# A change to a kernel

A Trainium2 kernel in raw Bass. Each change is traced through the code before it is run; then its result is given, and at the end why.

## The inputs

From the reference program:

~~~python
kernel_name = 'mk_lm_tower_d1_tok_ids768_r4_17db94'
~~~

The reference program's inputs, by name, type and shape:

~~~text
x: int32 [16, 512]
L0_tok_wte: float32 [50257, 192]
L0_tok_W_proj: float32 [512, 192]
L0_tok_ln_w: float32 [192]
L0_tok_ln_b: float32 [192]
L0_tok_W_val: float32 [512, 192]
L0_tok_W_out: float32 [192, 512]
L0_tok_trace0: float32 [8, 64, 64]
L0_attn_w_qkv: float32 [192, 576]
L0_attn_w_out: float32 [192, 192]
L0_ffn_w_fc: float32 [768, 192]
L0_ffn_b_fc: float32 [768]
L0_ffn_w_proj: float32 [192, 768]
L0_ffn_b_proj: float32 [192]
L0_ffn_alpha_e: float32 [3]
L0_ffn_alpha_r: float32 [3]
~~~

## The kernel

This version passes the check below. Parts that the changes do not touch are left out, as marked.

~~~python
from contextlib import ExitStack
import numpy as np
import concourse.bass as bass
from concourse import mybir
F32 = mybir.dt.float32
BF16 = mybir.dt.bfloat16
F32R = mybir.dt.float32r
I32 = mybir.dt.int32
ACT = mybir.ActivationFunctionType
ALU = mybir.AluOpType
AX_X = mybir.AxisListType.X
P = 128
B, S, D = 16, 512, 192
C = D // 2
CH = 8
TS = S // CH
LAG = 2
NG = TS // 4
NR = NG // 2
TH, TD = 8, 64
NH, HD = 12, 16
NT = S // P
HID, HC = 768, 6
EPS = 1e-5
DECAY = 0.99
UPDATE = 0.1 / (B * (S - LAG))
SCALE = float(D) ** -0.5
EMBED = [96, 144, 192]
RATIO = [2, 3, 4]
QPARTS = [0, 0, 1, 0, 1, 2]
KPARTS = [0, 1, 0, 2, 1, 0]
ST = 6 * HD
MAXIMA = NH * NT
STEPS = 24
LATE_MAX_AT = 0
H0_AT = (1, 2)
KEYS_AT = (3, 4)
NORM_AT = (5, 6)
PROJECT_AT = (8, 10, 11, 12)
LAST_SUMS_AT = 9
SUMS_AT = (13, 21)
HEADS_AT = (14, 15)
OUT_AT = (16, 19)
EARLY_MAX_AT = 17
VALUES_AT = (6, 10, 14, 18, 22)
LAST_VALUES_AT = 1
MAX_AT = [(int(s != KEYS_AT[0]), int(s in VALUES_AT + (LAST_VALUES_AT,)), int(s in VALUES_AT + (LAST_VALUES_AT,)),
           int(s in H0_AT + PROJECT_AT + OUT_AT), int(s in PROJECT_AT + (SUMS_AT[1] - 2,))) for s in range(STEPS)]
assert sum(sum(counts) for counts in MAX_AT) == MAXIMA
MAX_ALONE = [(0, 0, 0, 2, 2) if s in PROJECT_AT else (0, 0, 0, 0, 16 * (abs(s - EARLY_MAX_AT) == 1))
             for s in range(STEPS)]
LOTS = [(0, 8), (8, NH)]
W0_USES = [(0, 0), (1, 1), (2, 2), (3, 0), (4, 1)]
W0_PIECES = [(0, 0, 0, 0, 96), (0, 96, 1, 0, 32), (1, 0, 1, 32, 64), (1, 64, 0, 0, 64), (2, 0, 0, 64, 32),
             (2, 32, 1, 0, 96), (3, 0, 0, 0, 96), (3, 96, 1, 0, 32), (4, 0, 1, 32, 64)]
MIX_STEPS = 17 + 9 + 1
def wait(eng, sem, value):
    if not (isinstance(value, int) and value <= 0):
        eng.wait_ge(sem, value)
def wait_apart(eng, sem, value, passed):
    wait(eng, sem, value)
    if not isinstance(value, int):
        eng.sem_inc(passed, 1)
def tower(nc, ids, wte, wpT, wvT, wpN, woT, t0T, lnw, lnb, wqk, wout, w0T, bfc, w1T, bproj,
          al_e, al_r, out):
    lnx_d = nc.dram_tensor("lnx_d", [B, C, 2, S], F32).ap()
    parts_d = nc.dram_tensor("parts_d", [3, 4 * C, S], BF16).ap()
    h0_d = nc.dram_tensor("h0_d", [B, P, NT * D], F32).ap()
    y_d = nc.dram_tensor("y_d", [B, P, NT * D], F32).ap()
    with ExitStack() as top:
        places = {}
        def sb(name, shape, dt, ctx=top):
            places[name] = -(-nc.sbuf_base // 32) * 32
            return ctx.enter_context(nc.sbuf_tensor(name, shape, dt))
        def sem(name):
            return top.enter_context(nc.semaphore(name))
        ps = top.enter_context(nc.psum_tensor("ps", [P, 8, 512], F32))
        ident = sb("ident", [P, P], F32)
        M = sb("M", [C, 2, D], F32)
# ... lines 80 to 87 left out
        wout_s = sb("wout_s", [C, 2, D], F32)
        half = sb("half", [P, 8], F32)
        lnxb = sb("lnxb", [C, 2, S], F32)
        ae = sb("ae", [P, 3], F32)
        ar = sb("ar", [P, 3], F32)
# ... lines 93 to 96 left out
        ema = sb("ema", [C, 9], F32)
        c0 = sb("c0", [C, 2, HID], F32)
        c1 = sb("c1", [P, HC, D], F32)
        c0b = sb("c0b", [P, HC], F32)
        c1b = sb("c1b", [P, D], F32)
        wide = sb("wide", [P, 2 * B * S], F32)
        passed = sem("passed")
        d_const = sem("d_const")
        d_ffn = sem("d_ffn")
        g_const = sem("g_const")
        g_mask = sem("g_mask")
        d_al = sem("d_al")
        v_mix = sem("v_mix")
        v_wqk = sem("v_wqk")
        p_w0 = sem("p_w0")
        d_x = sem("d_x")
        d_lnx = [sem(f"d_lnx{k}") for k in range(4)]
        chain = [0]
        def step(dve, ins):
            chain[0] += 1
            ins.then_inc(v_mix, 1)
            dve.wait_ge(v_mix, chain[0])
        def mix_start(dve):
            dve.wait_ge(d_al, 32)
            dve.wait_ge(g_mask, 12)
            for i in range(3):
                step(dve, dve.tensor_scalar(a[:, 3 * i:3 * i + 3], ar[:, :], ae[:, i:i + 1], None, ALU.mult))
            step(dve, dve.memset(c0[:, :, :], 0.0))
            step(dve, dve.memset(c1[:, :, :], 0.0))
            step(dve, dve.memset(c0b[:, :], 0.0))
            step(dve, dve.memset(c1b[:, :], 0.0))
            step(dve, dve.tensor_scalar(ema[:, :], a[0:C, :], em[:, 0:1], None, ALU.mult))
            for ij in range(9):
                step(dve, dve.tensor_scalar(hma[:, ij, :], hm[:, ij, :], a[:, ij:ij + 1], None, ALU.mult))
        def mix(dve, ij):
            i, j = ij // 3, ij % 3
            e, h = EMBED[i], RATIO[j] * EMBED[i]
            dve.tensor_scalar(c0[:, 0, 0:h], c0[:, 0, 0:h], a[0:C, ij:ij + 1], None, ALU.add)
            if i:
                upper = a[0:C, ij:ij + 1] if i == 2 else ema[:, ij:ij + 1]
                dve.tensor_scalar(c0[:, 1, 0:h], c0[:, 1, 0:h], upper, None, ALU.add)
            for k in range((h + P - 1) // P):
                dve.tensor_scalar(c1[:, k, 0:e], c1[:, k, 0:e], hma[:, ij, k:k + 1], None, ALU.add)
            dve.tensor_tensor(c0b[:, :], c0b[:, :], hma[:, ij, :], ALU.add)
            step(dve, dve.tensor_scalar(c1b[:, 0:e], c1b[:, 0:e], a[:, ij:ij + 1], None, ALU.add))
        def mix_end(dve):
            dve.wait_ge(d_ffn, 16 * 4)
            dve.tensor_tensor(w0[:, :, :], w0[:, :, :], c0[:, :, :], ALU.mult)
            dve.tensor_tensor(w1[:, :, :], w1[:, :, :], c1[:, :, :], ALU.mult)
            dve.tensor_tensor(b0[:, :], b0[:, :], c0b[:, :], ALU.mult)
            step(dve, dve.tensor_tensor(b1[:, :], b1[:, :], c1b[:, :], ALU.mult))
        with ExitStack() as ph:
            tok = sb("tok", [P, TS + LAG, D], F32, ph)
            xn = sb("xn", [P, 2, 4, D + 2], F32, ph)
            idx = sb("idx", [P, TS], I32, ph)
            keeps = sb("keeps", [P, B], F32, ph)
            keep = sb("keep", [P, 1], F32, ph)
            st = sb("st", [P, 8, 6], F32, ph)
            mv = [sb(f"mv{k}", [P, 8, 2], F32, ph) for k in range(2)]
            ve = [sb(f"ve{k}", [P, 8], F32, ph) for k in range(2)]
            rstd = [sb(f"rstd{k}", [P, 8], F32, ph) for k in range(2)]
            zero = sb("zero", [P, D], F32, ph)
            wqk_s = sb("wqk_s", [C, 2, 2 * D], F32, ph)
            wp = sb("wp", [C + 1, 2, TH * TD], F32, ph)
            wv = sb("wv", [C, 2, TH * TD], F32, ph)
            wpn = sb("wpn", [2 * TD, TH // 2, D], F32, ph)
            wo = sb("wo", [TD, TH, D], F32, ph)
            t0 = sb("t0", [TD, TH, TD], F32, ph)
            lw = sb("lw", [C, 2], F32, ph)
            lb = sb("lb", [C, 2], F32, ph)
            bcol = sb("bcol", [C, 2, C + 1], F32, ph)
            G = sb("G", [C + 1, 2, D], F32, ph)
            U = sb("U", [C, 2, TH * TD], F32, ph)
            trace = sb("trace", [TD, TH, TD], F32, ph)
            X = sb("X", [2 * TD, TH // 2, D], F32, ph)
            gath = [sem(f"gath{k}") for k in range(4)]
            d_tail = sem("d_tail")
            d_idx = sem("d_idx")
            v_st = sem("v_st")
            v_ag = sem("v_ag")
            v_var = sem("v_var")
            p_rstd = sem("p_rstd")
            v_xn = sem("v_xn")
            t_tr = sem("t_tr")
            a_ln = sem("a_ln")
            t_G = sem("t_G")
            v_ch = sem("v_ch")
            v_bcol = sem("v_bcol")
            t_bw = sem("t_bw")
            v_wp = sem("v_wp")
            t_m = sem("t_m")
            c_m = sem("c_m")
            lnx = wide[0:C, :].rearrange("p (c n) -> p c n", c=2)
            tr = [[ps[0:C, 2 * k + c, :].rearrange("p (t q) -> p t q", t=4) for c in range(2)] for k in range(2)]
            G_ps = [ps[0:C, 4, 0:D], ps[0:C + 1, 5, 0:D]]
            trace_ps = ps[0:TD, 6, :].rearrange("p (h q) -> p h q", h=TH)
            X_ps = ps[:, 0:TH // 2, 0:D]
            M_ps = ps[0:C, 4:6, 0:D]
            def tile_of(t):
                return tok[:, bass.ds(t, 1), :].rearrange("p o f -> p (o f)")
            block = ph.enter_context(nc.Block())
            @block.sync
            def _(sp):
                sp.dma_start(idx[:, :], ids).then_inc(d_idx, 16)
                for to, of in ((lw[:, :], lnw), (lb[:, :], lnb), (wp[0:C, :, :], wpT), (wv[:, :, :], wvT),
                               (wpn[:, :, :], wpN), (wo[:, :, :], woT), (t0[:, :, :], t0T), (wqk_s[:, :, :], wqk),
                               (wout_s[:, :, :], wout)):
                    sp.dma_start(to, of).then_inc(d_const, 16)
                for to, of in ((w0[:, :, :], w0T), (w1[:, :, :], w1T), (b0[:, :], bfc),
                               (b1[:, :], bproj.to_broadcast([P, D]))):
                    sp.dma_start(to, of).then_inc(d_ffn, 16)
                sp.dma_start(ae[:, :], al_e.to_broadcast([P, 3])).then_inc(d_al, 16)
                sp.dma_start(ar[:, :], al_r.to_broadcast([P, 3])).then_inc(d_al, 16)
                sp.wait_ge(gath[0], 64)
                sp.dma_start(tok[0:P - 1, TS:TS + LAG, :], tok[1:P, 0:LAG, :]).then_inc(d_tail, 16)
                sp.dma_start(tok[P - 1:P, TS:TS + LAG, :], tok[0:1, 0:LAG, :]).then_inc(d_tail, 16)
                sp.wait_ge(a_ln, 2 * NG)
                for b in range(B):
                    if b == B // 2:
                        sp.wait_ge(d_lnx[0], 64)
                        sp.dma_start(lnxb[:, :, 1:S], lnx_d[0, :, :, 0:S - 1]).then_inc(d_x, 16)
                    sp.dma_start(lnx_d[b, :, :, :], lnx[:, :, b * S:(b + 1) * S]).then_inc(d_lnx[b // 4], 16)
            @block.gpsimd
            def _(pool):
                pool.wait_ge(d_idx, 16)
                def gather(t, done):
                    pool.indirect_dma_start(out=tok[:, t, :], out_offset=None, in_=wte,
                                            in_offset=bass.IndirectOffsetOnAxis(ap=idx[:, t:t + 1], axis=0)
                                            ).then_inc(done, 16)
                for t in range(12):
                    gather(t, gath[t // 4])
                pool.memset(half[:, :], -0.5).then_inc(g_const, 1)
                pool.memset(ident[:, :], 0.0).then_inc(g_const, 1)
                pool.memset(keeps[:, :], 1.0).then_inc(g_const, 1)
                pool.memset(lnxb[:, :, 0:1], 0.0).then_inc(g_const, 1)
                pool.wait_ge(g_const, 4)
                pool.affine_select(out=ident[:, :], in_=ident[:, :], compare_op=ALU.not_equal, fill=1.0,
                                   base=0, pattern=[[-1, P]], channel_multiplier=1).then_inc(g_const, 1)
                pool.affine_select(out=keeps[:, :], in_=keeps[:, :], compare_op=ALU.not_equal, fill=0.0,
                                   base=-(CH - 1), pattern=[[-CH, B]], channel_multiplier=1).then_inc(g_const, 1)
                for r in range(NR):
                    for g in (2 * r + 3, 2 * r + 4):
                        if g < NG:
                            wait(pool, gath[g % 4], 64 * (g // 4))
                            for t in range(4 * g, 4 * (g + 1)):
                                gather(t, gath[g % 4])
                        if g % 2:
                            pool.wait_ge(v_var, r + 1)
                            pool.tensor_tensor(rstd[r % 2][:, :], ve[r % 2][:, :], half[:, :],
                                               ALU.pow).then_inc(p_rstd, 1)
                pool.memset(hm[:, :, :], 1.0).then_inc(g_mask, 1)
                pool.wait_ge(g_mask, 1)
                pool.memset(em[:, :], 1.0).then_inc(g_mask, 1)
                pool.wait_ge(g_mask, 2)
                pool.affine_select(out=em[:, :], in_=em[:, :], compare_op=ALU.is_ge, fill=0.0,
                                   base=EMBED[1] - C - 1, pattern=[[0, 1]], channel_multiplier=-1).then_inc(g_mask, 1)
                for ij in range(9):
                    pool.wait_ge(g_mask, 3 + ij)
                    pool.affine_select(out=hm[:, ij, :], in_=hm[:, ij, :], compare_op=ALU.is_ge, fill=0.0,
                                       base=RATIO[ij % 3] * EMBED[ij // 3] - 1, pattern=[[-P, HC]],
                                       channel_multiplier=-1).then_inc(g_mask, 1)
            @block.scalar
            def _(act):
                act.wait_ge(d_const, 16 * 9)
                with act.Fori(0, NG // 2) as it:
                    for k in range(2):
                        g = 2 * it + k
                        act.wait_ge(t_tr, g + 1)
                        for c in range(2):
                            view = lnx[:, c, :].rearrange("p (q t) -> p t q", t=TS)
                            act.activation(view[:, bass.ds(4 * g, 4), :], tr[k][c], ACT.Identity,
                                           scale=lw[:, c:c + 1], bias=lb[:, c:c + 1]).then_inc(a_ln, 1)
                act.wait_ge(t_m, 1)
                for i in range(2):
                    act.copy(G[0:C + i, i, :], G_ps[i]).then_inc(c_m, 1)
                act.wait_ge(t_m, 2)
                for i in range(2):
                    act.copy(U[:, i, :], ps[0:C, i, :]).then_inc(c_m, 1)
                act.wait_ge(t_m, 4)
                act.copy(X[:, :, :], X_ps).then_inc(c_m, 1)
                act.wait_ge(t_m, 5)
                act.copy(M[:, :, :], M_ps).then_inc(c_m, 1)
            @block.vector
            def _(dve):
                dve.memset(xn[:, :, :, D:D + 1], 1.0).then_inc(v_ch, 1)
                dve.memset(zero[:, :], 0.0).then_inc(v_ch, 1)
                dve.memset(bcol[:, :, :], 0.0).then_inc(v_ch, 1)
                dve.wait_ge(v_ch, 3)
                dve.wait_ge(d_const, 16 * 9)
                dve.tensor_copy(bcol[:, :, C:C + 1], lb[:, :].rearrange("p (c o) -> p c o", o=1)).then_inc(v_bcol, 1)
                dve.wait_ge(t_bw, 1)
                for c in range(2):
                    dve.tensor_scalar(wp[0:C, c, :], wp[0:C, c, :], lw[:, c:c + 1], None, ALU.mult).then_inc(v_wp, 1)
                dve.tensor_copy(wp[C:C + 1, 1, :], ps[C:C + 1, 6, :]).then_inc(v_wp, 1)
                dve.tensor_scalar(t0[:, :, :], t0[:, :, :], DECAY, None, ALU.mult).then_inc(v_wp, 1)
                dve.tensor_copy(wqk_hi[:, :, :], wqk_s[:, :, :]).then_inc(v_wqk, 1)
                dve.wait_ge(v_wqk, 1)
                dve.tensor_tensor(wqk_lo[:, :, :], wqk_s[:, :, :], wqk_hi[:, :, :].bitcast(F32),
                                  ALU.subtract).then_inc(v_wqk, 1)
                def statistics(r, k, it, i):
                    wait(dve, gath[2 * k + i], 64 * (it + 1))
                    for j in range(4):
                        dve.bn_stats(st[:, 4 * i + j, :], tile_of(8 * r + 4 * i + j)).then_inc(v_st, 1)
                def variances(r, k):
                    wait_apart(dve, v_st, 8 * r + 8, passed)
                    wait_apart(dve, v_xn, 8 * (r - 1), passed)
                    for j in range(8):
                        dve.bn_aggr(mv[k][:, j, :], st[:, j, :]).then_inc(v_ag, 1)
                    dve.wait_ge(v_ag, 8 * r + 8)
                    dve.tensor_scalar(ve[k][:, :], mv[k][:, :, 1], EPS, None, ALU.add).then_inc(v_var, 1)
                def normalise(r, k):
                    dve.wait_ge(p_rstd, r + 1)
                    for i in range(2):
                        dve.wait_ge(t_G, 2 * r + i + 1)
                        for j in range(4):
                            m = 4 * i + j
                            dve.tensor_scalar(xn[:, i, j, 0:D], tile_of(8 * r + m), mv[k][:, m, 0:1],
                                              rstd[k][:, m:m + 1], ALU.subtract, ALU.mult).then_inc(v_xn, 1)
                def pair(r, k, k_next, it_next):
                    statistics(r + 1, k_next, it_next, 0)
                    normalise(r, k)
                    statistics(r + 1, k_next, it_next, 1)
                    variances(r + 1, k_next)
                for i in range(2):
                    statistics(0, 0, 0, i)
                variances(0, 0)
                pair(0, 0, 1, 0)
                pair(1, 1, 0, 1)
                with dve.Fori(1, NR // 2 - 1) as it:
                    pair(2 * it, 0, 1, it)
                    pair(2 * it + 1, 1, 0, it + 1)
                pair(NR - 2, 0, 1, NR // 2 - 1)
                dve.wait_ge(g_const, 6)
                dve.tensor_reduce(keep[:, :], keeps[:, :], AX_X, ALU.min).then_inc(v_ch, 1)
                dve.wait_ge(v_ch, 4)
                dve.wait_ge(d_tail, 32)
                dve.tensor_scalar(tok[:, TS:TS + LAG, :], tok[:, TS:TS + LAG, :], keep[:, 0:1], None,
                                  ALU.mult).then_inc(v_ag, 4)
                normalise(NR - 1, 1)
                mix_start(dve)
                dve.wait_ge(t_m, 3)
                dve.scalar_tensor_tensor(out=trace[:, :, :], in0=trace_ps, scalar=UPDATE, in1=t0[:, :, :],
                                         op0=ALU.mult, op1=ALU.add).then_inc(c_m, 1)
                for ij in range(3):
                    mix(dve, ij)
            @block.tensor
            def _(pe):
                pe.wait_ge(v_bcol, 1)
                for c in range(2):
                    last = pe.matmul(ps[0:C + 1, 6, :], bcol[:, c, :], wp[0:C, c, :], start=(c == 0), stop=(c == 1))
                last.then_inc(t_bw, 1)
                pe.matmul(G_ps[0], zero[:, 0:C], zero[:, :], start=True, stop=False).then_inc(t_G, 1)
                pe.matmul(G_ps[1], zero[:, 0:C + 1], zero[:, :], start=True, stop=False).then_inc(t_G, 1)
                pe.wait_ge(g_const, 5)
                def group(g, k):
                    pe.wait_ge(v_xn, 4 * g + 4)
                    wait(pe, a_ln, 2 * (g - 1))
                    for c in range(2):
                        for j in range(4):
                            last = pe.transpose(tr[k][c][:, j, :], xn[:, k, j, c * C:(c + 1) * C], ident[:, :])
                    last.then_inc(t_tr, 1)
                    pe.wait_ge(v_ag, 4 * (g + 2))
                    for j in range(4):
                        later = tile_of(4 * g + j + LAG)
                        pe.matmul(G_ps[0], xn[:, k, j, 0:C], later, start=False, stop=False)
                        last = pe.matmul(G_ps[1], xn[:, k, j, C:D + 1], later, start=False, stop=False)
                    last.then_inc(t_G, 1)
                group(0, 0)
                group(1, 1)
                with pe.Fori(1, NG // 2) as it:
                    group(2 * it, 0)
                    group(2 * it + 1, 1)
# ... lines 369 to 371 left out
                pe.wait_ge(v_wp, 4)
                pe.wait_ge(a_ln, 2 * NG)
                for i in range(2):
                    for c in range(2):
# ... lines 376 to 416 left out
        E = wide[:, 0:16 * S].rearrange("p (u j i n) -> p u j i n", u=2, j=4, i=2)
# ... lines 418 to 420 left out
        ROWS = ST + 2
# ... lines 422 to 427 left out
        t_h0, a_h0 = sem("t_h0"), sem("a_h0")
# ... lines 429 to 445 left out
        mb = ps[:, 7, :]
        def tiles(room, k):
            return room[:, k * NT * D:(k + 1) * NT * D].rearrange("p (t e) -> p t e", t=NT)
        hin, yin = [tiles(rest_room, 0), tiles(wide, 0)], [tiles(rest_room, 1), tiles(wide, 1)]
        hs, fz = [tiles(x_room, 0), tiles(wide, 20)], tiles(x_room, 1)
# ... lines 451 to 454 left out
        def over(name, shape, dt, at):
            return nc.alloc_sbuf_tensor_at(name, shape, dt, offset=at)
# ... lines 457 to 479 left out
        def load_sums(sp, n, k):
            wait(sp, f_h, n - 1)
            for to, of in ((hin[k], h0_d), (yin[k], y_d)):
                sp.dma_start(to.rearrange("p t e -> p (t e)"),
                             of[bass.ds(n, 1), :, :].rearrange("o p m -> (o p) m")).then_inc(f_ld[k], 16)
        def ffn_variances(dve, n, k):
            dve.wait_ge(f_ld[k], 16 * (n - k) + 32)
            wait(dve, f_hb, NT * (n - 1))
            wait(dve, f_z, NT * n)
            dve.tensor_tensor(hs[k], hin[k], yin[k], ALU.add).then_inc(f_h, 1)
            dve.wait_ge(f_h, n + 1)
            for t in range(NT):
                dve.bn_stats(st3[:, t, :], hs[k][:, t, :]).then_inc(f_st, 1)
            wait_apart(dve, f_st, NT * n + NT, passed)
            for t in range(NT):
                dve.bn_aggr(mv3[:, t, :], st3[:, t, :]).then_inc(f_ag, 1)
            dve.wait_ge(f_ag, NT * n + NT)
            dve.tensor_scalar(ve3[:, :], mv3[:, :, 1], EPS, None, ALU.add).then_inc(f_var, 1)
        def ffn_deviations(pool, n):
            pool.wait_ge(f_var, n + 1)
            pool.tensor_tensor(rstd3[:, :], ve3[:, :], half[:, 0:NT], ALU.pow).then_inc(f_rstd, 1)
        def ffn_normalise(dve, n, k):
            dve.wait_ge(f_rstd, n + 1)
            wait(dve, f_zt, 2 * n)
            for t in range(NT):
                dve.tensor_scalar(fz[:, t, :], hs[k][:, t, :], mv3[:, t, 0:1], rstd3[:, t:t + 1],
                                  ALU.subtract, ALU.mult).then_inc(f_z, 1)
        def ffn_transpose(pe, n, c):
            width = (P, D - P)[c]
# ... lines 509 to 529 left out
        def _(sp):
            def load_x(n):
                wait_apart(sp, t_h0, 2 * n, passed)
                sp.dma_start(lnxb[:, :, 1:S], lnx_d[bass.ds(n, 1), :, :, 0:S - 1].rearrange("o p c t -> (o p) c t")
                             ).then_inc(d_x, 16)
            def store_h0(n):
                wait_apart(sp, a_h0, 2 * n + 2, passed)
                sp.dma_start(h0_d[bass.ds(n, 1), :, :].rearrange("o p m -> (o p) m"),
                             h0[:, :, :].rearrange("p t e -> p (t e)")).then_inc(d_h0, 16)
            def store_part(n, r):
                for g in range(3):
                    wait_apart(sp, d_st[g], 192 * n, passed)
                sp.wait_ge((a_hi, v_mid, p_lo)[r], (4, 2, 2)[r] * (n + 1))
                sp.dma_start(parts_d[r, :, :].rearrange("(c p) t -> p c t", p=C),
                             part[r][:, :, :]).then_inc(d_pt[r], 16)
            def load_stacks(n, par, g, part_no):
                wait_apart(sp, d_pt[part_no], 16 * n + 16, passed)
                wait(sp, t_qk, STEPS * (n - 2) + 8 * (g + 1))
                for which, parts, stack in ((0, QPARTS, qs[par]), (1, KPARTS, ks[par])):
# ... lines 549 to 559 left out
            def store_y(n):
                wait_apart(sp, a_y, 2 * n + 2, passed)
                sp.dma_start(y_d[bass.ds(n, 1), :, :].rearrange("o p m -> (o p) m"),
                             y[:, :, :].rearrange("p t e -> p (t e)")).then_inc(d_y, 16)
            def sequence(b, par, ahead=True, first=False, front=True, last=False):
                load_max(b, par, 1)
                if front:
                    store_h0(b + 2)
                if ahead:
                    load_x(b + 3)
                if front:
                    store_part(b + 2, 0)
                    load_stacks(b + 2, par, 0, 0)
                if not last:
                    load_max(b + 1, 1 - par, 0)
                if front:
                    for r in (1, 2):
                        store_part(b + 2, r)
                    for r in (1, 2):
                        load_stacks(b + 2, par, 0, r)
                if not first:
                    store_y(b - 1)
                if front:
                    for g in (1, 2):
                        for r in range(3):
                            load_stacks(b + 2, par, g, r)
            store_h0(0)
            load_x(1)
            for r in range(3):
                store_part(0, r)
            for g in range(3):
                for r in range(3):
                    load_stacks(0, 0, g, r)
            store_h0(1)
            load_x(2)
            for r in range(3):
                store_part(1, r)
            for k in range(1, 4):
                sp.wait_ge(d_lnx[k], 64)
            for g in range(3):
                if g == 2:
                    load_max(0, 0, 0)
                for r in range(3):
                    load_stacks(1, 1, g, r)
            sequence(0, 0, first=True)
            sequence(1, 1)
            with sp.Fori(1, B // 2 - 2) as it:
                sequence(2 * it, 0)
                sequence(2 * it + 1, 1)
            sequence(B - 4, 0)
# ... lines 610 to 624 left out
        def _(pool):
            def norm(n):
                for i in range(2):
                    pool.wait_ge(v_v2, 2 * n + i + 1)
                    pool.tensor_tensor(rstd2[:, 2 * i:2 * i + 2], ve2[:, 2 * i:2 * i + 2], half[:, 0:2],
                                       ALU.pow).then_inc(p_r2, 1)
            def split(n):
                for w in range(2):
                    pool.wait_ge(a_hi, 4 * n + 2 * w + 2)
                    wait(pool, v_mid, 2 * n)
                    pool.tensor_tensor(rest[:, 2 * w:2 * w + 2, :], x[:, 2 * w:2 * w + 2, :],
                                       part[0][:, 2 * w:2 * w + 2, :], ALU.subtract).then_inc(p_rest, 1)
                for w in range(2):
                    pool.wait_ge(v_mid, 2 * n + w + 1)
                    wait(pool, d_pt[2], 16 * n)
                    pool.tensor_tensor(part[2][:, 2 * w:2 * w + 2, :], rest[:, 2 * w:2 * w + 2, :],
                                       part[1][:, 2 * w:2 * w + 2, :], ALU.subtract).then_inc(p_lo, 1)
            pool.memset(ks[0][ST:ROWS, :, :], 1.0).then_inc(g_ones, 1)
            for k in range(2):
                pool.wait_ge(g_ones, 1 + k)
                pool.memset(kaug[k][:, :, :, HD:2 * HD], 1.0).then_inc(g_ones, 1)
            pool.wait_ge(g_ones, 3)
            for n in range(2):
                norm(n)
                split(n)
            for k in range(4):
                pool.wait_ge(d_lnx[k], 64)
            pool.wait_ge(p_lo, 4)
            pool.memset(ks[1][ST:ROWS, :, :], 1.0).then_inc(g_ones, 1)
            pool.wait_ge(g_ones, 4)
            pool.wait_ge(v_mix, MIX_STEPS)
            pool.tensor_copy(w0_hi[:, :, :], w0[:, :, :]).then_inc(p_w0, 1)
            pool.wait_ge(p_w0, 1)
            pool.tensor_tensor(w0_lo[:, :, :], w0[:, :, :], w0_hi[:, :, :].bitcast(F32),
                               ALU.subtract).then_inc(p_w0, 1)
            norm(2)
            split(2)
            with pool.Fori(3, B) as n:
                norm(n)
                split(n)
            pool.wait_ge(t_qk, STEPS * (B - 1))
            pool.memset(w0c[P // 2:P, 4, :].bitcast(F32), 0.0).then_inc(p_w0c, 1)
            pool.wait_ge(p_w0c, 1)
            pool.tensor_copy(w1c[:, :, 0, :], w1[:, :, :]).then_inc(p_w1c, 1)
            pool.wait_ge(p_w1c, 1)
            pool.tensor_tensor(w1c[:, :, 1, :], w1[:, :, :], w1c[:, :, 0, :].bitcast(F32),
                               ALU.subtract).then_inc(p_w1c, 1)
            ffn_deviations(pool, 0)
        @block.scalar
        def _(act):
# ... lines 675 to 681 left out
            def zh_copy(n, c, bank=7):
                act.wait_ge(t_zt, 2 * n + c + 1)
                wait(act, t_pr, 4 * n)
                act.copy(zT_hi[:, c, :], ps[0:C, bank, :]).then_inc(a_zh, 1)
# ... lines 686 to 719 left out
            def sequence(b, par, main=True, first=False, front=True, last=False):
                for s in range(STEPS):
                    if main:
                        exp(b, s)
                        if s in (VALUES_AT[1], VALUES_AT[3]):
                            o_copy(b, s // 8 - 1)
                    if s == LAST_VALUES_AT and not first:
                        o_copy(b - 1, 2)
                    if s in H0_AT and front:
                        h0_copy(b + 2, H0_AT.index(s))
                    if s in KEYS_AT and not last:
                        k_copy(b + 1, 1 - par, KEYS_AT.index(s))
                    if s in NORM_AT and front:
                        zh_copy(b + 2, NORM_AT.index(s))
                    if s in PROJECT_AT and front:
                        x_copy(b + 2, PROJECT_AT.index(s))
                    if s in HEADS_AT and not first:
                        aT_copy(b - 1, HEADS_AT.index(s))
                    if s in OUT_AT and not first:
                        y_copy(b - 1, OUT_AT.index(s))
# ... lines 740 to 746 left out
            for k in range(4):
                act.wait_ge(d_lnx[k], 64)
            sequence(0, 0, first=True)
            sequence(1, 1)
# ... lines 751 to 766 left out
        def _(dve):
            def norm(n, i):
                dve.wait_ge(a_h0, 2 * n + i + 1)
                for t in (2 * i, 2 * i + 1):
                    dve.bn_stats(st2[:, t, :], h0[:, t, :]).then_inc(v_s2, 1)
                wait_apart(dve, v_s2, NT * n + 2 * i + 2, passed)
                for t in (2 * i, 2 * i + 1):
                    dve.bn_aggr(mv2[:, t, :], st2[:, t, :]).then_inc(v_a2, 1)
                dve.wait_ge(v_a2, NT * n + 2 * i + 2)
                dve.tensor_scalar(ve2[:, 2 * i:2 * i + 2], mv2[:, 2 * i:2 * i + 2, 1], EPS, None,
                                  ALU.add).then_inc(v_v2, 1)
            def normalise(n, i):
                dve.wait_ge(p_r2, 2 * n + i + 1)
                if i == 0:
                    wait(dve, t_zt, 2 * n)
                    wait(dve, d_y, 16 * (n - 3))
                for t in (2 * i, 2 * i + 1):
                    dve.tensor_scalar(z[:, t, :], h0[:, t, :], mv2[:, t, 0:1], rstd2[:, t:t + 1],
                                      ALU.subtract, ALU.mult).then_inc(v_z, 1)
            def z_low(n, c, bank=7):
                dve.wait_ge(a_zh, 2 * n + c + 1)
                dve.tensor_tensor(zT_lo[:, c, :], ps[0:C, bank, :], zT_hi[:, c, :].bitcast(F32),
                                  ALU.subtract).then_inc(v_zl, 1)
            def middle(n, w):
                dve.wait_ge(p_rest, 2 * n + w + 1)
                wait(dve, d_pt[1], 16 * n)
                dve.tensor_copy(part[1][:, 2 * w:2 * w + 2, :], rest[:, 2 * w:2 * w + 2, :]).then_inc(v_mid, 1)
            def maxima(n, k):
                dve.wait_ge(t_mx, MAXIMA * n + k + 1)
                if k % (8 * NT) == 0:
                    wait(dve, t_mt, 2 * n - 1 + k // (8 * NT))
                dve.tensor_reduce(mx[:, k % NT, k // NT:k // NT + 1], ps[:, 4 + k % 2, :], AX_X,
                                  ALU.max).then_inc(v_mx, 1)
            def max_rows(n, lot):
                rows, heads = mrow[lot], LOTS[lot][1] - LOTS[lot][0]
                dve.wait_ge(t_mt, 2 * n + lot + 1)
                wait(dve, d_m[lot], 32 * n)
                dve.tensor_scalar(rows[:, 0, :], mb[0:heads, :], -1.0, None, ALU.mult).then_inc(v_mh, 1)
                dve.wait_ge(v_mh, 2 * n + lot + 1)
                dve.scalar_tensor_tensor(out=rows[:, 1, :], in0=mb[0:heads, :], scalar=-1.0, in1=rows[:, 0, :],
                                         op0=ALU.mult, op1=ALU.subtract).then_inc(v_m, 1)
            def weigh(n, par, g):
                heads = mb[:, :].rearrange("p (t h c) -> p t h c", t=NT, h=4)
# ... lines 810 to 813 left out
                dve.tensor_tensor(at[par][:, :, 64 * g:64 * (g + 1)].rearrange("p t (h d) -> p t h d", h=4),
                                  heads[:, :, :, 0:HD], recip[:, :, :, :].to_broadcast([P, NT, 4, HD]),
                                  ALU.mult).then_inc(v_nm, 1)
            def sequence(b, par, main=True, first=False, front=True, last=False):
                k = 0
                for s in range(STEPS):
                    counts = (MAX_AT if main else MAX_ALONE)[s]
                    for place in range(5):
                        if place == 3 and s == H0_AT[1] and front:
                            norm(b + 2, 0)
                        if place == 4:
                            if s == LATE_MAX_AT and main:
                                max_rows(b, 1)
                            if s == H0_AT[1] + 1 and front:
                                norm(b + 2, 1)
                                if not main:
                                    mix_end(dve)
                                normalise(b + 2, 0)
                                normalise(b + 2, 1)
                            if s in NORM_AT and front:
                                z_low(b + 2, NORM_AT.index(s))
                            if s == LAST_SUMS_AT and not first:
                                weigh(b - 1, 1 - par, 2)
                            if s in (PROJECT_AT[1] + 2, PROJECT_AT[3] + 3) and front:
                                middle(b + 2, (s - PROJECT_AT[1]) // 3)
                            if s in SUMS_AT and main:
                                weigh(b, par, SUMS_AT.index(s))
                            if s == EARLY_MAX_AT and not last:
                                max_rows(b + 1, 0)
                        if not last:
                            for _ in range(counts[place]):
                                maxima(b + 1, k)
                                k += 1
            for ij in range(3, 5):
                mix(dve, ij)
            for i in range(2):
                norm(0, i)
            for i in range(2):
                normalise(0, i)
            for c in range(2):
                z_low(0, c, bank=6 + c)
            for ij in range(5, 8):
                mix(dve, ij)
            middle(0, 0)
            mix(dve, 8)
            middle(0, 1)
            sequence(-1, 1, main=False, first=True)
            sequence(0, 0, first=True)
            sequence(1, 1)
            with dve.Fori(1, B // 2 - 2) as it:
                sequence(2 * it, 0)
                sequence(2 * it + 1, 1)
            sequence(B - 4, 0)
            sequence(B - 3, 1)
            sequence(B - 2, 0, front=False)
            sequence(B - 1, 1, front=False, last=True)
            dve.wait_ge(t_kt, 2 * B)
            ffn_variances(dve, 0, 0)
            ffn_normalise(dve, 0, 0)
            weigh(B - 1, 1, 2)
            ffn_low(dve, 0, 0)
        @block.tensor
        def _(pe):
            def h0_tiles(n, i, t, bank=7):
                if i == 0 and t == 0:
                    pe.wait_ge(d_x, 16 * n + 16)
                for c in range(2):
                    last = pe.matmul(ps[:, bank, t * D:(t + 1) * D],
                                     lnxb[:, c, (2 * i + t) * P:(2 * i + t + 1) * P], M[:, c, :],
                                     start=(c == 0), stop=(c == 1))
                if t == 1:
# ... lines 885 to 1095 left out
        def _(sp):
            def store(n, k):
                wait_apart(sp, f_res, NT * n + NT, passed)
                sp.dma_start(out[bass.ds(n, 1), :, :].rearrange("o (t p) e -> p (o t) e", p=P),
                             res[k][:, :, :]).then_inc(f_out[k], 16)
            load_sums(sp, 1, 1)
            load_sums(sp, 2, 0)
            load_sums(sp, 3, 1)
            store(0, 0)
            with sp.Fori(0, B // 2 - 2) as it:
                for k in range(2):
                    load_sums(sp, 2 * it + k + 4, k)
                    store(2 * it + k + 1, 1 - k)
            store(B - 3, 1)
            store(B - 2, 0)
            store(B - 1, 1)
            for k in range(2):
                sp.wait_ge(f_out[k], 16 * (B // 2))
        @block.gpsimd
        def _(pool):
            def residual(n, k):
                wait(pool, f_res, NT * (n - 1))
                for t in range(NT):
                    pool.tensor_tensor(hb[k][:, t, :], hs[k][:, t, :], b1[:, :], ALU.add).then_inc(f_hb, 1)
            def low_act(n, k, m):
                pool.wait_ge(f_act, 2 * (HC * n + m) + 2)
                if m == 0:
                    wait(pool, f_dn, NT * (n - 1))
                pool.tensor_tensor(act_lo[k][:, m, :], act_s[k][:, m, :], act_hi[k][:, m, :].bitcast(F32),
                                   ALU.subtract).then_inc(f_lo, 1)
            def sequence(n, k, ahead=2):
                if ahead > 1:
                    ffn_deviations(pool, n + 2)
                for m in range(HC):
                    low_act(n, k, m)
                if ahead > 0:
                    residual(n + 1, 1 - k)
            residual(0, 0)
            ffn_deviations(pool, 1)
            sequence(0, 0)
            sequence(1, 1)
            with pool.Fori(1, B // 2 - 1) as it:
                sequence(2 * it, 0)
                sequence(2 * it + 1, 1)
            sequence(B - 2, 0, ahead=1)
            sequence(B - 1, 1, ahead=0)
        @block.scalar
        def _(act):
            def gelu(n, k, m):
                act.wait_ge(f_up, HC * n + m + 1)
                if m == 0:
                    wait(act, f_lo, HC * (n - 1))
                bank = ps[:, (2 * k + m) % 4, :]
                act.activation(act_s[k][:, m, :], bank, ACT.Gelu_apprx_tanh, bias=b0[:, m:m + 1]).then_inc(f_act, 1)
                if m == 0:
                    wait(act, f_dn, NT * (n - 1))
                act.activation(act_hi[k][:, m, :], bank, ACT.Gelu_apprx_tanh, bias=b0[:, m:m + 1]).then_inc(f_act, 1)
            def sequence(n, k, last=False):
                for m in range(HC):
                    if m == HC - 1 and not last:
                        for c in range(2):
                            ffn_high(act, n + 1, 1 - k, c)
                    gelu(n, k, m)
            sequence(0, 0)
            sequence(1, 1)
            with act.Fori(1, B // 2 - 1) as it:
                sequence(2 * it, 0)
                sequence(2 * it + 1, 1)
            sequence(B - 2, 0)
            sequence(B - 1, 1, last=True)
        @block.vector
        def _(dve):
            def result(n, k, t):
                dve.wait_ge(f_dn, NT * n + t + 1)
                if t == 0:
                    dve.wait_ge(f_hb, NT * n + NT)
                    wait(dve, f_out[k], 8 * (n - k))
                dve.tensor_tensor(res[k][:, t, :], ps[:, 6 + t % 2, 0:D], hb[k][:, t, :], ALU.add).then_inc(f_half, 1)
                dve.wait_ge(f_half, NT * n + t + 1)
                dve.tensor_tensor(res[k][:, t, :], ps[:, 6 + t % 2, D:2 * D], res[k][:, t, :], ALU.add).then_inc(f_res, 1)
            def sequence(n, k, first=False, norms=True):
                if norms:
                    ffn_variances(dve, n + 2, k)
                if not first:
                    result(n - 1, 1 - k, 0)
                ffn_low(dve, n + 1, 1 - k)
                if not first:
                    for t in range(1, NT):
                        result(n - 1, 1 - k, t)
                if norms:
                    ffn_normalise(dve, n + 2, k)
            ffn_variances(dve, 1, 1)
            ffn_normalise(dve, 1, 1)
            sequence(0, 0, first=True)
            sequence(1, 1)
            with dve.Fori(1, B // 2 - 1) as it:
                sequence(2 * it, 0)
                sequence(2 * it + 1, 1)
            sequence(B - 2, 0, norms=False)
            for n, k in ((B - 2, 0), (B - 1, 1)):
                for t in range(NT):
                    result(n, k, t)
        @block.tensor
        def _(pe):
            def up(n, k, m):
                if m == 0:
                    pe.wait_ge(f_zl, 3 * n + 3)
                wait(pe, f_act, 2 * (HC * n + m - 3))
                for j, (w, z_part) in enumerate(W0_USES):
                    last = pe.matmul(ps[:, (2 * k + m) % 4, :], w0c[:, w, m * P:(m + 1) * P], zc[k][:, z_part, :],
                                     start=(j == 0), stop=(j == len(W0_USES) - 1))
                last.then_inc(f_up, 1)
            def down(n, k, t):
                wait(pe, f_res, NT * n + t - 1)
                bank = ps[:, 6 + t % 2, 0:2 * D]
                for m in range(HC):
                    if t == 0:
                        pe.wait_ge(f_lo, HC * n + m + 1)
                    pe.matmul(bank, act_hi[k][:, m, t * P:(t + 1) * P],
                              w1c[:, m, :, :].rearrange("p a e -> p (a e)"), start=(m == 0), stop=False)
                    last = pe.matmul(bank[:, 0:D], act_lo[k][:, m, t * P:(t + 1) * P], w1c[:, m, 0, :],
                                     start=False, stop=(m == HC - 1))
                last.then_inc(f_dn, 1)
            def sequence(n, k, first=False, last=False):
                for m in range(HC):
                    if m == HC - 1 and not last:
                        for c in range(2):
                            ffn_transpose(pe, n + 1, c)
                    up(n, k, m)
                if not first:
                    for t in range(NT):
                        down(n - 1, 1 - k, t)
            pe.wait_ge(d_w0c, 16 * len(W0_PIECES))
            pe.wait_ge(p_w1c, 2)
            sequence(0, 0, first=True)
            sequence(1, 1)
            with pe.Fori(1, B // 2 - 1) as it:
                sequence(2 * it, 0)
                sequence(2 * it + 1, 1)
            sequence(B - 2, 0)
            sequence(B - 1, 1, last=True)
            for t in range(NT):
                down(B - 1, 1, t)
def layouts(x, wte, W_proj, ln_w, ln_b, W_val, W_out, trace0, w_qkv, w_out, w_fc, b_fc, w_proj, b_proj, ae, ar):
    chunks = lambda w: np.ascontiguousarray(w.reshape(2, C, -1).transpose(1, 0, 2))
    return {
        "ids": x.reshape(B * CH, TS), "wte": wte,
        "wpT": chunks(W_proj.T), "wvT": chunks(W_val.T),
        "wpN": np.ascontiguousarray(W_proj.reshape(TH // 2, 2 * TD, D).transpose(1, 0, 2)),
# ... lines 1245 to 1252 left out
_INS = ['x', 'L0_tok_wte', 'L0_tok_W_proj', 'L0_tok_ln_w', 'L0_tok_ln_b', 'L0_tok_W_val', 'L0_tok_W_out',
        'L0_tok_trace0', 'L0_attn_w_qkv', 'L0_attn_w_out', 'L0_ffn_w_fc', 'L0_ffn_b_fc', 'L0_ffn_w_proj',
        'L0_ffn_b_proj', 'L0_ffn_alpha_e', 'L0_ffn_alpha_r']
def kernel(**inputs):
# ... lines 1257 to 1260 left out
    ins = {k: nc.dram_tensor(k, v.shape, mybir.dt.from_np(v.dtype), kind="ExternalInput").ap()
           for k, v in arrays.items()}
    out = nc.dram_tensor("out", (B, S, D), F32, kind="ExternalOutput").ap()
# ... lines 1264 to 1267 left out
~~~

## The check

Each version is built for the chip and then run in the instruction-level simulator with its race detector on. The run must end, and the outputs must be finite and agree with the reference within bounds. A version can fail by a data race, a semaphore race, a deadlock, NaN or inf, wrong values, a read of memory that it has not written, or a refusal by the build. The simulator fills memory that was never written with NaN and refuses most reads of bytes that still belong to an earlier tile.

## Change 1, to the kernel above

~~~diff
--- before.py
+++ after.py
@@ -54,6 +54,9 @@
 W0_PIECES = [(0, 0, 0, 0, 96), (0, 96, 1, 0, 32), (1, 0, 1, 32, 64), (1, 64, 0, 0, 64), (2, 0, 0, 64, 32),
              (2, 32, 1, 0, 96), (3, 0, 0, 0, 96), (3, 96, 1, 0, 32), (4, 0, 1, 32, 64)]
 MIX_STEPS = 17 + 9 + 1
+RSQRT_SEED = 0x5F3759DF
+NEWTON = 3
+RSQRT_STEPS = 1 + 3 * NEWTON
 def wait(eng, sem, value):
     if not (isinstance(value, int) and value <= 0):
         eng.wait_ge(sem, value)
@@ -116,15 +119,14 @@
             chain[0] += 1
             ins.then_inc(v_mix, 1)
             dve.wait_ge(v_mix, chain[0])
+        def mix_rooms(dve):
+            for room in (c0[:, :, :], c1[:, :, :], c0b[:, :], c1b[:, :]):
+                step(dve, dve.memset(room, 0.0))
         def mix_start(dve):
             dve.wait_ge(d_al, 32)
-            dve.wait_ge(g_mask, 12)
             for i in range(3):
                 step(dve, dve.tensor_scalar(a[:, 3 * i:3 * i + 3], ar[:, :], ae[:, i:i + 1], None, ALU.mult))
-            step(dve, dve.memset(c0[:, :, :], 0.0))
-            step(dve, dve.memset(c1[:, :, :], 0.0))
-            step(dve, dve.memset(c0b[:, :], 0.0))
-            step(dve, dve.memset(c1b[:, :], 0.0))
+            dve.wait_ge(g_mask, 12)
             step(dve, dve.tensor_scalar(ema[:, :], a[0:C, :], em[:, 0:1], None, ALU.mult))
             for ij in range(9):
                 step(dve, dve.tensor_scalar(hma[:, ij, :], hm[:, ij, :], a[:, ij:ij + 1], None, ALU.mult))
@@ -155,6 +157,7 @@
             mv = [sb(f"mv{k}", [P, 8, 2], F32, ph) for k in range(2)]
             ve = [sb(f"ve{k}", [P, 8], F32, ph) for k in range(2)]
             rstd = [sb(f"rstd{k}", [P, 8], F32, ph) for k in range(2)]
+            newt = sb("newt", [P, 8], F32, ph)
             zero = sb("zero", [P, D], F32, ph)
             wqk_s = sb("wqk_s", [C, 2, 2 * D], F32, ph)
             wp = sb("wp", [C + 1, 2, TH * TD], F32, ph)
@@ -175,7 +178,7 @@
             v_st = sem("v_st")
             v_ag = sem("v_ag")
             v_var = sem("v_var")
-            p_rstd = sem("p_rstd")
+            v_rs = sem("v_rs")
             v_xn = sem("v_xn")
             t_tr = sem("t_tr")
             a_ln = sem("a_ln")
@@ -211,39 +214,27 @@
                 sp.dma_start(tok[0:P - 1, TS:TS + LAG, :], tok[1:P, 0:LAG, :]).then_inc(d_tail, 16)
                 sp.dma_start(tok[P - 1:P, TS:TS + LAG, :], tok[0:1, 0:LAG, :]).then_inc(d_tail, 16)
                 sp.wait_ge(a_ln, 2 * NG)
-                for b in range(B):
-                    if b == B // 2:
-                        sp.wait_ge(d_lnx[0], 64)
-                        sp.dma_start(lnxb[:, :, 1:S], lnx_d[0, :, :, 0:S - 1]).then_inc(d_x, 16)
+                sp.dma_start(lnxb[:, :, 1:S], lnx[:, :, 0:S - 1]).then_inc(d_x, 16)
+                for b in range(B // 2):
                     sp.dma_start(lnx_d[b, :, :, :], lnx[:, :, b * S:(b + 1) * S]).then_inc(d_lnx[b // 4], 16)
             @block.gpsimd
             def _(pool):
-                pool.wait_ge(d_idx, 16)
-                def gather(t, done):
-                    pool.indirect_dma_start(out=tok[:, t, :], out_offset=None, in_=wte,
-                                            in_offset=bass.IndirectOffsetOnAxis(ap=idx[:, t:t + 1], axis=0)
-                                            ).then_inc(done, 16)
-                for t in range(12):
-                    gather(t, gath[t // 4])
-                pool.memset(half[:, :], -0.5).then_inc(g_const, 1)
                 pool.memset(ident[:, :], 0.0).then_inc(g_const, 1)
                 pool.memset(keeps[:, :], 1.0).then_inc(g_const, 1)
+                pool.memset(half[:, :], -0.5).then_inc(g_const, 1)
                 pool.memset(lnxb[:, :, 0:1], 0.0).then_inc(g_const, 1)
                 pool.wait_ge(g_const, 4)
                 pool.affine_select(out=ident[:, :], in_=ident[:, :], compare_op=ALU.not_equal, fill=1.0,
                                    base=0, pattern=[[-1, P]], channel_multiplier=1).then_inc(g_const, 1)
                 pool.affine_select(out=keeps[:, :], in_=keeps[:, :], compare_op=ALU.not_equal, fill=0.0,
                                    base=-(CH - 1), pattern=[[-CH, B]], channel_multiplier=1).then_inc(g_const, 1)
-                for r in range(NR):
-                    for g in (2 * r + 3, 2 * r + 4):
-                        if g < NG:
-                            wait(pool, gath[g % 4], 64 * (g // 4))
-                            for t in range(4 * g, 4 * (g + 1)):
-                                gather(t, gath[g % 4])
-                        if g % 2:
-                            pool.wait_ge(v_var, r + 1)
-                            pool.tensor_tensor(rstd[r % 2][:, :], ve[r % 2][:, :], half[:, :],
-                                               ALU.pow).then_inc(p_rstd, 1)
+                pool.wait_ge(d_idx, 16)
+                for t in range(TS):
+                    if t % 4 == 0:
+                        wait(pool, gath[t // 4 % 4], 64 * (t // 16))
+                    pool.indirect_dma_start(out=tok[:, t, :], out_offset=None, in_=wte,
+                                            in_offset=bass.IndirectOffsetOnAxis(ap=idx[:, t:t + 1], axis=0)
+                                            ).then_inc(gath[t // 4 % 4], 16)
                 pool.memset(hm[:, :, :], 1.0).then_inc(g_mask, 1)
                 pool.wait_ge(g_mask, 1)
                 pool.memset(em[:, :], 1.0).then_inc(g_mask, 1)
@@ -255,6 +246,9 @@
                     pool.affine_select(out=hm[:, ij, :], in_=hm[:, ij, :], compare_op=ALU.is_ge, fill=0.0,
                                        base=RATIO[ij % 3] * EMBED[ij // 3] - 1, pattern=[[-P, HC]],
                                        channel_multiplier=-1).then_inc(g_mask, 1)
+                pool.wait_ge(a_ln, 2 * NG)
+                for b in range(B // 2, B):
+                    pool.dma_start(lnx_d[b, :, :, :], lnx[:, :, b * S:(b + 1) * S]).then_inc(d_lnx[b // 4], 16)
             @block.scalar
             def _(act):
                 act.wait_ge(d_const, 16 * 9)
@@ -281,6 +275,7 @@
                 dve.memset(xn[:, :, :, D:D + 1], 1.0).then_inc(v_ch, 1)
                 dve.memset(zero[:, :], 0.0).then_inc(v_ch, 1)
                 dve.memset(bcol[:, :, :], 0.0).then_inc(v_ch, 1)
+                mix_rooms(dve)
                 dve.wait_ge(v_ch, 3)
                 dve.wait_ge(d_const, 16 * 9)
                 dve.tensor_copy(bcol[:, :, C:C + 1], lb[:, :].rearrange("p (c o) -> p c o", o=1)).then_inc(v_bcol, 1)
@@ -304,8 +299,22 @@
                         dve.bn_aggr(mv[k][:, j, :], st[:, j, :]).then_inc(v_ag, 1)
                     dve.wait_ge(v_ag, 8 * r + 8)
                     dve.tensor_scalar(ve[k][:, :], mv[k][:, :, 1], EPS, None, ALU.add).then_inc(v_var, 1)
+                def deviations(r, k):
+                    y = rstd[k]
+                    dve.wait_ge(v_var, r + 1)
+                    dve.tensor_scalar(y[:, :].bitcast(I32), ve[k][:, :].bitcast(I32), -0.5, float(RSQRT_SEED),
+                                      ALU.mult, ALU.add).then_inc(v_rs, 1)
+                    for i in range(NEWTON):
+                        dve.wait_ge(v_rs, RSQRT_STEPS * r + 3 * i + 1)
+                        dve.tensor_tensor(newt[:, :], y[:, :], y[:, :], ALU.mult).then_inc(v_rs, 1)
+                        dve.wait_ge(v_rs, RSQRT_STEPS * r + 3 * i + 2)
+                        dve.scalar_tensor_tensor(out=newt[:, :], in0=newt[:, :], scalar=-0.5, in1=ve[k][:, :],
+                                                 op0=ALU.mult, op1=ALU.mult).then_inc(v_rs, 1)
+                        dve.wait_ge(v_rs, RSQRT_STEPS * r + 3 * i + 3)
+                        dve.scalar_tensor_tensor(out=y[:, :], in0=newt[:, :], scalar=1.5, in1=y[:, :],
+                                                 op0=ALU.add, op1=ALU.mult).then_inc(v_rs, 1)
                 def normalise(r, k):
-                    dve.wait_ge(p_rstd, r + 1)
+                    wait_apart(dve, v_rs, RSQRT_STEPS * (r + 1), passed)
                     for i in range(2):
                         dve.wait_ge(t_G, 2 * r + i + 1)
                         for j in range(4):
@@ -317,9 +326,11 @@
                     normalise(r, k)
                     statistics(r + 1, k_next, it_next, 1)
                     variances(r + 1, k_next)
+                    deviations(r + 1, k_next)
                 for i in range(2):
                     statistics(0, 0, 0, i)
                 variances(0, 0)
+                deviations(0, 0)
                 pair(0, 0, 1, 0)
                 pair(1, 1, 0, 1)
                 with dve.Fori(1, NR // 2 - 1) as it:
@@ -334,10 +345,12 @@
                                   ALU.mult).then_inc(v_ag, 4)
                 normalise(NR - 1, 1)
                 mix_start(dve)
+                for ij in range(4):
+                    mix(dve, ij)
                 dve.wait_ge(t_m, 3)
                 dve.scalar_tensor_tensor(out=trace[:, :, :], in0=trace_ps, scalar=UPDATE, in1=t0[:, :, :],
                                          op0=ALU.mult, op1=ALU.add).then_inc(c_m, 1)
-                for ij in range(3):
+                for ij in range(4, 9):
                     mix(dve, ij)
             @block.tensor
             def _(pe):
@@ -584,6 +597,7 @@
                         for r in range(3):
                             load_stacks(b + 2, par, g, r)
             store_h0(0)
+            sp.wait_ge(d_lnx[0], 64)
             load_x(1)
             for r in range(3):
                 store_part(0, r)
@@ -844,18 +858,13 @@
                             for _ in range(counts[place]):
                                 maxima(b + 1, k)
                                 k += 1
-            for ij in range(3, 5):
-                mix(dve, ij)
             for i in range(2):
                 norm(0, i)
             for i in range(2):
                 normalise(0, i)
             for c in range(2):
                 z_low(0, c, bank=6 + c)
-            for ij in range(5, 8):
-                mix(dve, ij)
             middle(0, 0)
-            mix(dve, 8)
             middle(0, 1)
             sequence(-1, 1, main=False, first=True)
             sequence(0, 0, first=True)
~~~

### Trace

1. The diff, hunk by hunk.
 - Constants: `RSQRT_SEED`, `NEWTON = 3`, `RSQRT_STEPS = 10`.
 - `mix_rooms` takes the four memsets of `c0`, `c1`, `c0b`, `c1b` out of `mix_start`, and the `g_mask` wait moves below the products into `a`.
 - New tile `newt` [128, 8]; semaphore `v_rs` replaces `p_rstd`.
 - Sync: `lnxb` is filled from `lnx` in SBUF, and only b = 0..7 are stored.
 - Pool: memsets come first, then 64 gathers without the `ALU.pow` work. After the masks come the stores b = 8..15.
 - Vector: `mix_rooms` early, new `deviations`, `normalise` waits `v_rs`, and all nine `mix` calls sit in phase one.
 - Phase two: a sync wait on `d_lnx[0]` before `load_x(1)`; the vector mixes 3..8 are removed.

2. `v_mix` count. `mix_rooms` gives 4 steps. `mix_start` gives 3 + 1 + 9 = 13, making 17. Nine mixes give 26, and `mix_end` gives 27. `MIX_STEPS` is 17 + 9 + 1 = 27, and the pool waits for that. The Python counter `chain` follows emission order on the one vector queue: rooms, start, mixes 0..3, trace, mixes 4..8, then `mix_end` in `sequence(-1, ...)`. No step sits in a hardware loop, so every trip count is one.

3. Contents of the mix. The memsets finish at `v_mix` 4 before any `mix` reads `c0`. The three products into `a` need `ae` and `ar`, covered by `dve.wait_ge(d_al, 32)`. `em` is first read by the `ema` instruction and `hm` by the `hma` ones, both after `dve.wait_ge(g_mask, 12)`. The pool mask count is 1 + 1 + 1 + 9 = 12. `c0` and the others are allocated in `top`, apart from every phase-one tile, so zeroing them early hits nothing live.

4. Space. `newt` adds 32 bytes per partition, inside `ph`. The printed large tiles are `wide` 65536, `tok` 50688, `xn` 6208 and the weight tiles of that phase, about 34000. With the mix and top tiles the estimate is near 208000 bytes, against about 212992 usable. The growth is small. Top-level `places` do not move, because `newt` is allocated after `wide` and inside `ph`, which is released before the later top tiles are allocated.

5. Arithmetic of `deviations`. The first instruction reads the bits of `ve` as int32, multiplies by -0.5, adds 1597463007.0 and writes int32 into `rstd[k]`. Would the conversion spoil it? The Trainium skill states that the Vector engine computes in fp32 and converts integer operands, exact only below 2^24. Bit patterns near 10^9 are rounded to a multiple of 64 or so. The relative change in y is about 10^-5, far under the seed error of about 3.4%. The result is near 10^9 and fits int32. Then newt = y·y, newt = -0.5·newt·v, y = (newt + 1.5)·y, which is Newton's rule for v^-1/2. The errors run 3.4e-2, about 1.8e-3, about 5e-6, then fp32 rounding. `EPS` keeps v above zero, so no pattern is zero or negative. All operands are SBUF tiles from partition 0, so no mixed quadrants appear.

6. `v_rs` values. For r = 0: the seed gives 1. i = 0 waits 1, gives 2, waits 2, gives 3, waits 3, gives 4. i = 1 waits 4 and ends at 7. i = 2 waits 7 and ends at 10. `normalise(0)` waits 10. For r = 3, inside the loop: the seed gives 31, the last update 40, and `normalise(3)` waits 40. For r = 7: 71 up to 80, and `normalise(7)` waits 80. Each read after write on the vector queue has its semaphore, which matters because the DRAIN gives no such safety. Within one trip each wait value is met by exactly one increment.

7. Reuse of the buffers. Does the seed of round r overwrite `rstd[r % 2]` while `normalise(r - 2)` still reads it? `variances(r)` waits `v_xn` for 8(r - 1), which is the end of `normalise(r - 2)`. For r = 2 that is 8, the end of `normalise(0)`. `ve[k]` at r was last read in `deviations(r - 2)`, whose final update is awaited by `normalise(r - 2)`. `newt` is read last by the third update of r, before `v_rs` 10(r + 1). Its next write waits for 10(r + 1) + 1. No pair is left open. `ve` itself is guarded by `dve.wait_ge(v_var, r + 1)`.

8. Consecutive register waits. `normalise` puts `wait_apart` on `v_rs`, followed by the `t_G` wait. Inside `deviations` every wait has a compute instruction after it. The builder's register limit is not printed; the expressions have the form already used (`8 * r + 8`).

9. Gathers. For t = 0..15 the wait value is 0 and is skipped. At t = 16, `gath[0]` must reach 64, which is group 0 in full. At t = 60, `gath[3]` must reach 192. Were more gathers in flight than earlier? Before, groups 0..3 could also be out before the first wait on `gath[0]`, so the limit is 16 both times. Each `tok[:, t, :]` is written by one gather, so losing the `v_var` pacing opens no overwrite. The tail copy into `tok[:, TS:TS + LAG]` waits `gath[0]` for 64, and group 4 adds to it only after 64 was reached.

10. Removed waits on pool: `v_var` only. `g_const` runs 1..4 by the memsets, then 5 (`ident`) and 6 (`keeps`). PE waits 5 and vector waits 6, as the order gives. `half` is memset among the first four and still read later.

11. The direct fill of `lnxb`. Sync waits `a_ln` 32, which is all activations of `lnx`. `lnx[:, :, 0:S - 1]` is batch 0, tokens 0..510, since the column is q·64 + t and partitions 0..7 form batch 0. The destination `lnxb[:, :, 1:S]` has the same [96, 2, 511] shape. Partitions come from dim 0 only, so the access is legal. `d_x` reaches 16 once, and PE waits 16 for n = 0.

12. The split store. b = 0..3 and 4..7 on sync give `d_lnx[0]` and `d_lnx[1]` 64 each; b = 8..11 and 12..15 on pool give the other two 64 each. No semaphore is shared by both queues. Pool waits `a_ln` 32 first. Could that be a cycle? ACT needs `t_tr`, PE needs `v_xn`, and vector needs gathers already issued. Vector's `g_mask` 12 is issued before pool's `a_ln` wait. There is no ring.

13. Reads of `lnx_d`. The sync queue lost its phase-one wait on `d_lnx[0]`; the new `sp.wait_ge(d_lnx[0], 64)` stands before `load_x(1)`. `load_x(2)` reads b = 2, in the same group. `load_x(3)` in `sequence(0, 0)` comes after `for k in range(1, 4)`. Later loads up to b = 15 follow those waits too.

14. Reuse of `wide` while the pool stores still read it. ACT's `exp` comes after waits on all four `d_lnx`, and so does the pool memset of `ks[1]`. The sync `load_stacks(1, ...)` follows the waits as well. The layout at 418 to 427 is left out, but these guards cover all four counts whichever queue did the store.

15. Phase two vector. With the mixes gone, `norm(0, i)` waits `a_h0` on its own, and `mix_end` still waits `d_ffn` 64. Nothing between them used a mix semaphore value.

16. Weighing. No fault was found in the printed lines. The riskiest new access is the int32 write of the seed into `rstd[k]` in the loop, closed by the `v_xn` wait of `variances` and the conversion rule of step 5. Next is the read of `lnx_d[1]`, closed by `sp.wait_ge(d_lnx[0], 64)`. The residual risk is the builder's handling of more register waits. The forecast is a pass.

Verdict before the run: it passes the check (chance of passing: 88 in 100).

### Result

The version passed the check. It also gave the right result on a Trainium2 chip.

## Why change 1 passed

A near version failed with a data race:

~~~text
RaceCondition: Single-core race (core 0)
READ(lnx_d) without proper synchronization with prior op WRITE(lnx_d) that updates d_lnx0 to 32, but this READ only waited on d_lnx0 >= 0. Both are SDMA packets (numbered per (queue, engine) ring, over the whole run, in the order their producers registered them): prior is packets on HWDGE queue of SP (qSPDynamicHW) engines 0,1,2,3,4,5,6,7,8,9,10,11,12,13,14,15 (#20 on engine 0); current is packets on HWDGE queue of SP (qSPDynamicHW) engines 0,1,2,3,4,5,6,7,8,9,10,11,12,13,14,15 (#28 on engine 0): same ring (engine 0), but no packet from #20 up to (not including) #28 carries DMB, and a bit on t [cut]
[cut]
~~~

From that version to this one:

~~~diff
--- before.py
+++ after.py
@@ -598,4 +598,5 @@
                             load_stacks(b + 2, par, g, r)
             store_h0(0)
+            sp.wait_ge(d_lnx[0], 64)
             load_x(1)
             for r in range(3):
~~~

The easiest place to break was the read of `lnx_d` by `load_x(1)`. Before the change, the sync queue ran `sp.wait_ge(d_lnx[0], 64)` at `b == B // 2`, ahead of its own read of `lnx_d[0]`. That wait also covered the later `load_x(1)`, `load_x(2)` and `load_x(3)`, whose batches are all in the group of `d_lnx[0]`. The change fills `lnxb` straight from `lnx`, so the early read and its wait both go.

The wait chain that remains does not replace it: `store_h0(0)` waits on `a_h0`, which follows from `d_x` and says nothing about the stores to `lnx_d`. The later sync loop waits only on `d_lnx[1]` to `d_lnx[3]`.

The near version lacks only `sp.wait_ge(d_lnx[0], 64)` before `load_x(1)`. Its message names a read of `lnx_d` against the write that "updates d_lnx0 to 32". With 16 per store, that is the second store, b = 1, and the only printed read of that batch is `load_x(1)`. Both are on the SP queue, on the same ring. The deciding rule is on a skill page: two DMAs through one engine are not ordered, and the reader must wait for the full completion count. Four stores of 16 make 64, which the added line awaits.

The trace in hindsight. The forecast was right. Step 13 decided it: it saw the sync queue lose its phase-one wait on `d_lnx[0]` and named the new line before `load_x(1)` that replaces it. Recounted: `v_mix` 4 + 13 + 9 + 1 = 27, `v_rs` 10 per round up to 80, `gath[3]` 192 at t = 60.

Step 14 rested on the left-out layout and body of `exp` and on the partly left-out `load_stacks`, and step 4 on an estimated space total. The pass settles the space and the register-wait doubt of steps 8 and 16. Step 16 ranked the seed write above the `lnx_d` read; the near run shows the latter is the real edge.

To carry over. When a change removes a DMA read together with the wait in front of it, list the later reads on that queue that relied on the same wait, and check that each still waits for the full completion count of the stores it reads.
